# A change to a kernel

A Trainium2 kernel in raw Bass. Each change is traced through the code before it is run; then its result is given, and at the end why.

## The inputs

The reference program's inputs, by name, type and shape:

~~~text
L0_attn_x: float32 [16, 256, 128]
L0_attn_norm_w: float32 [128]
L0_attn_Win: float32 [128, 256]
L0_attn_b_in: float32 [256]
L0_attn_conv_w: float32 [256, 1, 4]
L0_attn_conv_b: float32 [256]
L0_attn_A: float32 [256, 16, 16]
L0_attn_Bm: float32 [256, 16, 1]
L0_attn_Cm: float32 [256, 1, 16]
L0_attn_Wout: float32 [256, 128]
L0_attn_b_out: float32 [128]
L0_ffn_router_w: float32 [128, 64]
L0_ffn_shared_gate_w: float32 [128, 64]
L0_ffn_shared_up_w: float32 [128, 64]
L0_ffn_shared_down_w: float32 [64, 128]
L0_ffn_expert_gate_k: float32 [64, 128, 64]
L0_ffn_expert_up_k: float32 [64, 128, 64]
L0_ffn_expert_down_k: float32 [64, 64, 128]
L1_attn_W_charge: float32 [1, 128]
L1_attn_b_charge: float32 [1]
L1_attn_W_shell: float32 [64, 128]
L1_attn_b_shell: float32 [64]
L1_attn_omega: float32 [32, 64]
L1_attn_rff_bias: float32 [32]
L1_attn_W_combine: float32 [64, 320]
L1_attn_W_v: float32 [128, 128]
L1_attn_b_v: float32 [128]
L1_attn_W_out: float32 [128, 128]
L1_attn_b_out: float32 [128]
L1_attn_log_temp: float32 []
L1_ffn_router_w: float32 [8, 128]
L1_ffn_w1: float32 [128, 1024]
L1_ffn_w2: float32 [1024, 128]
L2_attn_Wq: float32 [128, 128]
L2_attn_Wk: float32 [128, 128]
L2_attn_Wv: float32 [128, 128]
L2_attn_Wp: float32 [128, 128]
L2_attn_bp: float32 [128]
L2_attn_conv_w: float32 [128, 3]
L2_attn_conv_b: float32 [128]
L2_ffn_W1: float32 [4, 128, 512]
L2_ffn_b1: float32 [4, 512]
L2_ffn_W2: float32 [4, 512, 128]
L2_ffn_b2: float32 [4, 128]
L2_ffn_Wu: float32 [128, 1]
L2_ffn_bu: float32 [1]
L3_attn_Wk: float32 [128, 128]
L3_attn_Wv: float32 [128, 128]
L3_attn_Wr: float32 [128, 128]
L3_attn_Wo: float32 [128, 128]
L3_attn_time_decay: float32 [128]
L3_attn_time_first: float32 [128]
L3_attn_mix_k: float32 [1, 1, 128]
L3_attn_mix_v: float32 [1, 1, 128]
L3_attn_mix_r: float32 [1, 1, 128]
L3_ffn_Wg: float32 [8, 128, 128]
L3_ffn_Wu: float32 [8, 128, 128]
L3_ffn_Wd: float32 [8, 128, 128]
L3_ffn_Wr: float32 [128, 8]
L3_ffn_temperature: float32 [1]
~~~

## The kernel

This version passes the check below. Parts that the changes do not touch are left out, as marked.

~~~python
from contextlib import ExitStack
import concourse.bass as bass
from concourse import mybir
F32 = mybir.dt.float32
F32R = mybir.dt.float32r
BF16 = mybir.dt.bfloat16
ALU = mybir.AluOpType
ACT = mybir.ActivationFunctionType
AX_X = mybir.AxisListType.X
P = 128
BATCH, SEQ, D = 16, 256, 128
TOKENS = BATCH * SEQ
TILES = TOKENS // P
GROUP = 512
# ... lines 15 to 19 left out
TAPS = 4
EPS = 1e-5
class Chip:
# ... lines 23 to 25 left out
    def sb(self, name, shape, dt=F32, stack=None):
        return (stack or self.stack).enter_context(self.nc.sbuf_tensor(name, shape, dt))
    def ps(self, name, shape=(P, 512), dt=F32, stack=None):
        return (stack or self.stack).enter_context(self.nc.psum_tensor(name, list(shape), dt))
    def spot(self):
        return (self.nc.sbuf_base + 31) // 32 * 32
    def at(self, name, shape, dt, offset):
        return self.nc.alloc_sbuf_tensor_at(name, shape, dt, offset=offset)
    def sem(self, name, stack=None):
        if stack is None:
            return self.stack.enter_context(self.nc.semaphore(name))
# ... lines 37 to 63 left out
    k.ypsum = k.ps("ypsum")
# ... lines 65 to 69 left out
    def view(t, shift=0):
# ... lines 71 to 92 left out
        self.kind, self.e, self.index = kind, experts, index
        self.logits = 1 if kind == "steps" else experts
class Chain:
    def __init__(self, eng, sem, base):
        self.eng, self.sem, self.base, self.n = eng, sem, base, 0
    def then(self, instruction):
        self.n += 1
        instruction.then_inc(self.sem, 1)
        self.eng.wait_ge(self.sem, self.base + self.n)
# ... lines 102 to 130 left out
class Moe:
    def __init__(self, name, kind, chunks, route, unit, sources, shared=None, load=None):
        self.name, self.kind, self.chunks, self.route = name, kind, chunks, route
        self.sources, self.shared = sources, shared
        self.per_row = 2 if route.e == 64 else 1
        self.masks = route.e // self.per_row
# ... lines 137 to 142 left out
        self.before = k.load_count[:self.slots]
# ... lines 144 to 147 left out
    def wait_load(self, eng, c):
        load = self.load_of(c)
        slot = load % self.slots
        eng.wait_ge(self.loaded[slot], self.before[slot] + 16 * len(self.sources) * (load // self.slots + 1))
    def load(self, sp, lo_split, after=None):
        for at in range(0, self.all, self.step):
            load = self.load_of(at)
            slot = load % self.slots
            if load >= self.slots:
                sp.wait_ge(lo_split, (load - self.slots + 1) * self.step)
            here = slot * self.step
            for i, src in enumerate(self.sources):
                experts, chunks = src.shape[1], self.chunks
# ... lines 161 to 170 left out
        at = c % (self.slots * self.step)
# ... lines 172 to 175 left out
def share_params(k):
# ... lines 177 to 180 left out
    k.b1 = k.sb("ffn2_b1", [P, 16])
    k.b2 = k.sb("ffn2_b2", [4, P])
    first = {"top8": 0, "top2": 64, "steps": 72, "zone": 73}
# ... lines 184 to 236 left out
def events(k, stage, names, stack):
    return {n: k.sem(f"{stage}_{n}", stack) for n in names.split()}
# ... lines 239 to 244 left out
    at = 0
    for name, _ in SPLIT[2:8] if l == 2 else SPLIT[8:]:
# ... lines 247 to 251 left out
def load_attn(k, first_stack):
    io, nc = k.io, k.nc
    sb = k.sb
    raw = {}
# ... lines 256 to 262 left out
    with ExitStack() as early:
# ... lines 264 to 271 left out
        square = ("L1_attn_W_v", "L1_attn_W_out", "L2_attn_Wq", "L2_attn_Wk", "L2_attn_Wv", "L2_attn_Wp",
# ... lines 273 to 301 left out
        ev = events(k, "prep", "in tables act turned copied link pe2 kept", early)
        first, others = loads[:len(square)], loads[len(square):]
# ... lines 304 to 310 left out
        with nc.Block() as block:
            def load_some(eng, half):
                with nc.allow_non_contiguous_dma(reason="a few columns of parameters"):
                    for t, src in first[half::2]:
                        eng.dma_start(t[:, :], src).then_inc(k.params_in, 16)
                    for t, src in others[half::2]:
                        eng.dma_start(t, src).then_inc(ev["in"], 16)
# ... lines 318 to 349 left out
            def _(act):
                act.wait_ge(ev["in"], total)
                act.activation(e0[:, :], raw["log_temp"][:, :], ACT.Abs).then_inc(ev["act"], 1)
# ... lines 353 to 355 left out
                act.activation(e2[:, :], e1[:, :], ACT.Ln, bias=1.0).then_inc(ev["act"], 1)
                act.wait_ge(ev["tables"], 3)
                act.activation(a["decay"][:, :], dist[:, :], ACT.Exp, scale=-0.3 / 10.0).then_inc(ev["act"], 1)
                act.activation(a["w_log"], raw["decay"][:, :], ACT.Exp).then_inc(ev["act"], 1)
# ... lines 360 to 430 left out
def send_masks(k, sp, r):
    rows = k.mask_rows[r.kind]
    for g in range(GROUPS):
        sp.wait_ge(k.masks_done, r.index * GROUPS + g + 1)
        sp.dma_start(rows[:, g * GROUP:(g + 1) * GROUP], k.weights_t[0:r.e, g * GROUP:(g + 1) * GROUP])\
          .then_inc(k.mask_out[g], 16)
    for g in range(GROUPS):
        sp.wait_ge(k.mask_out[g], 16 * (r.index + 1))
class Bank:
    def __init__(self, psum):
        self.psum, self.sem, self.value = psum, None, 0
    def claim(self, pe):
        if self.sem is not None:
            pe.wait_ge(self.sem, self.value)
        return self.psum
    def until(self, sem, value):
        self.sem, self.value = sem, value
class Host:
    def __init__(self, moe, index, first):
        self.moe, self.index, self.first = moe, index, first
        self.kind, self.chunks = moe.kind, moe.all
        self.gated = moe.kind == "gated"
# ... lines 453 to 458 stand in the diff
        return not (self.shared and c == self.chunks - 1)
    def mask_of(self, c):
        return c * self.moe.masks // self.moe.chunks
class Plan:
    def __init__(self, moes):
        self.hosts, self.chunk, self.counted, self.up = [], [], [], []
        for i, moe in enumerate(moes):
            host = Host(moe, i, len(self.chunk))
            self.hosts.append(host)
# ... lines 468 to 474 stand in the diff
        for at, (host, g, c) in enumerate(self.chunk):
            if host.masked(c):
                key = (host.index, g, host.mask_of(c))
                if key not in self.mask_no:
                    m = self.mask_no[key] = len(self.masks)
                    counts[m % MASK_RING] += 16 * host.moe.per_row
                    self.masks.append([key, at, at, counts[m % MASK_RING]])
                self.masks[self.mask_no[key]][2] = at
# ... lines 483 to 499 left out
                    assert self.route[l, g] == seen.get(name, 0), (engine, name, l, g)
                    seen[name] = seen.get(name, 0) + 1
        kept = [s[1:2] + s[3:] for s in self.steps("dve") if s[1] in ("add", "moments") and s[2:4] != ("moe", 3)]
        assert [s[0] for s in kept] == ["add", "moments"] * len(self.norm)
    def place(self, kind, l, g, off):
        host = self.hosts[l if kind == "moe" else l - 1]
        at = host.first + (g + 1) * host.chunks + off
        edge = self.hosts[1].first + 11
        if (kind, l) == ("att", 1) and at >= edge:
            if off < 44:
                return edge + (at - edge) * 0.62 + (4.2 if g == 7 else 0)
            post = self.hosts[1].first + (15, 31)[g - 6]
            return post + off - 44 if off <= 52 else post + 12 + (off - 54) * 0.85
        return at
    def steps(self, engine):
        out = []
        for l in range(4):
            for g in range(GROUPS):
                out += [(self.place("moe", l, g, off), name, "moe", l, g) for off, name in MOE_STEPS[engine]
                        if l < 3 or name in LAST_STEPS]
                if l:
                    out += [(self.place("att", l, g, off), name, "att", l, g) for off, name in ATT_STEPS[l][engine]]
        for l, first, every in SPLIT_AT:
            for c in range(self.hosts[l].chunks):
                if engine in ("act", "dve"):
                    out.append((first + c * every + (engine == "dve"), "split", "moe", l, c))
        if engine == "act":
# ... lines 527 to 532 stand in the diff
SPLIT_AT = ((1, 250, 1), (2, 266, 2), (3, 300, 2))
def post_steps(at):
    return {"pe": ((at + 1, "y_turn"), (at + 6, "x_turn")), "act": ((at + 5, "normalize"), (at + 7, "hi")),
            "dve": ((at + 2, "add"), (at + 3, "moments"), (at + 8, "lo")), "pool": ((at + 4, "rstd"),), "sp": ()}
# ... lines 537 to 565 left out
def flow(k, io, first_at):
# ... lines 567 to 571 left out
    plan = Plan((ffn0(io), ffn1(io), ffn2(io), ffn3(io)))
    hosts = plan.hosts
# ... lines 574 to 576 left out
    with ExitStack() as st:
        sb = lambda name, shape, dt=F32: k.sb(f"flow_{name}", shape, dt, st)
        hi_at = k.spot()
        s.hi = sb("hi", [P, 3, C, P], F32R)
        lo_at = k.spot()
        s.lo = sb("lo", [P, 3, C, P], F32R)
        late = k.at("flow_raw_late", [P, 3, C, P], F32, lo_at)
        for h, first in ((1, 0), (2, 8), (3, 24)):
# ... lines 585 to 588 left out
        s.raw = sb("raw", [P, 3, 4, P])
        first_2_at = k.spot()
        sb("first", [P, 2, GROUP])
        second_at = k.spot()
        sb("second", [P, 1792])
        mask = sb("mask", [P, MASK_RING, GROUP])
        rows = sb("weight_rows", [P, GROUP])
        acts, alo = [], []
        for i in range(A_RING):
# ... lines 598 to 604 stand in the diff
        shell, square = (k.at(f"flow_{n}", [P, GROUP], F32, first_2_at + 2048 * i) for i, n in enumerate(("shell", "square")))
        phisT, phiT = (k.at(f"flow_{n}", [P, GROUP], F32, first_2_at + 2048 * i) for i, n in enumerate(("phisT", "phiT")))
        Z = k.at("flow_Z", [P, GT, 320], F32, second_at)
        ang, turns = (k.at(f"flow_{n}", [P, GT, 64], F32, second_at + 5120 + 1024 * i) for i, n in enumerate(("ang", "turns")))
        pair = k.at("flow_pairs", [P, 2, GT, 64], F32, second_at + 5120)
        L, PT = (k.at(f"flow_{n}", [P, GB, 384], F32, second_at + 3072 * i) for i, n in enumerate(("L", "PT")))
        r2, r, q = sb("r2", [P, GT]), sb("r", [P, GT]), sb("q", [P, GT])
        top, total, inv = sb("top", [P, GB, 2]), sb("total", [P, GB, 2]), sb("inv", [P, GB, 2])
        shift, minus = sb("shift", [P, GT]), sb("minus", [P, 1])
# ... lines 614 to 633 left out
        spot = raw_at + 8192
# ... lines 635 to 639 left out
        rneg, sv, ov, out3, vs = (k.at(f"flow_at3_{n}", [P, GROUP], F32, early[i])
                                  for i, n in enumerate(("rneg", "sv", "ov", "out", "values")))
        b2_rows = [k.at(f"flow_b2_rows{i}", [4, GROUP], F32, early[5 + i]) for i in range(2)]
        pair3 = k.at("flow_zone_pairs", [P, 2, GT, 64], F32, early[7])
        exps = k.at("flow_zone_exps", [P, 2, GT, 8], F32, spot + 3 * 2080 + 2048 + 512)
        o2 = most
        before, after = peak[:, :, 0:SEQ], peak[:, :, 1:SEQ + 1]
        G = [Bank(k.ps(f"flow_G{i}", stack=st)) for i in range(2)]
        U = [Bank(k.ps(f"flow_U{i}", stack=st)) for i in range(2)]
# ... lines 649 to 655 stand in the diff
                    "logits_psum l_copied l_link top_done exp_done p_link p_done p_turned pT_done "
                    "logits aff choose dist zexp parts parts_turned b2_in0 b2_in1 in1 in2 in3 consts2 consts3 rounded2 rounded3 "
                    "q2_psum k2_psum v2_psum low_done kq_exp q2_done k2_done vT2_done k2_turned v2_turned k2_copied v2_copied "
                    "kv_psum kv_done num_psum att_done link2 "
                    "k3_psum v3_psum r3_psum zeros most_done args_done e1_done exps_done rneg_done rexp_done v3_copied "
# ... lines 661 to 666 stand in the diff
            return s.route if l == 0 else hosts[l].moe.route
        def xn_tile(t, g, j, back=0):
            at = (g * GB + j // 2) * PADDED + 1 + j % 2 * P - back
# ... lines 670 to 674 left out
        with nc.Block() as block:
            @block.tensor
            def _(pe):
# ... lines 678 to 704 left out
                def project_1(g):
                    view = lo_hi(k, g)
                    pe.wait_ge(ev["lo"], plan.norm["moe", 0, g] + 1)
# ... lines 708 to 782 left out
                def affinities(l, g):
# ... lines 784 to 786 left out
                    pe.wait_ge(ev["lo"], plan.norm["att", l, g] + 1)
# ... lines 788 to 801 left out
                def project_2(g):
                    view = lo_hi(k, g)
                    pe.wait_ge(ev["lo"], plan.norm["moe", 1, g] + 1)
# ... lines 805 to 844 left out
                def output_2(g):
                    pe.wait_ge(ev["att_done"], g + 1)
                    pe.matmul(B1.psum[:, :], a["wp_t"], att[:, :], start=False, stop=True).then_inc(ev["y_ready"], 1)
                    B1.until(ev["y"], plan.fill["att", 2, g] + 1)
                def project_3(g):
                    view = lo_hi(k, g)
                    pe.wait_ge(ev["lo"], plan.norm["moe", 2, g] + 1)
# ... lines 852 to 869 left out
                def gate_up(at):
# ... lines 871 to 873 left out
                    if g == 0:
                        if not h.masked(c):
                            pe.wait_ge(ev["padded"], 4)
                        pe.wait_ge(ev["lo_split"], split_of[h.index] + c + 1)
                    if h.index and c == 0:
                        pe.wait_ge(ev["lo"], plan.norm["att", h.index, g] + 1)
# ... lines 880 to 904 stand in the diff
                    if name == "y_turn":
                        y_turn(kind, l, g)
                    elif name == "x_turn":
                        x_turn(kind, l, g)
                    elif name == "affinities":
                        affinities(l, g)
                    elif name == "weights":
                        weights(l, g)
# ... lines 913 to 925 stand in the diff
                def split_first(c):
                    s.wait_load(act, c)
                    for raw, hi, _ in s.pieces(c):
                        last = copy(hi, raw)
                    last.then_inc(ev["hi_split"], 1)
# ... lines 931 to 937 stand in the diff
                        last = [key for key, m in plan.fill.items() if m == n - 1][0]
                        act.wait_ge(ev["y_turned"], plan.turn[last] + 1)
                    if kind == "moe":
                        act.wait_ge(ev["down_done"], hosts[l].at(g, 0) + hosts[l].chunks)
                        copy(k.yT[:, :], k.ypsum[:, :]).then_inc(ev["y"], 1)
                    else:
                        act.wait_ge(ev["y_ready"], g + 1)
                        act.activation(k.yT[:, :], B1.psum[:, :], ACT.Identity, bias=a["wp_bias"]).then_inc(ev["y"], 1)
                def normalize(kind, l, g):
                    n = plan.norm[kind, l, g]
                    act.wait_ge(ev["shift"], n + 1)
# ... lines 949 to 954 left out
                def hi(kind, l, g):
                    act.wait_ge(ev["xn_turned"], plan.norm[kind, l, g] + 1)
                    copy(lo_hi(k, g)(k.xh), by_batch(turn_bank(kind, l).psum[:, :])).then_inc(ev["hi"], 1)
# ... lines 958 to 962 left out
                def value_rows(g):
                    if g == 0:
                        act.wait_ge(ev["lo_split"], C)
# ... lines 966 to 972 left out
                def values_1(g):
                    act.wait_ge(ev["v_turned"], g + 1)
                    copy(V[:, :, :], B1.psum[:, :].rearrange("p (j d) -> p j d", j=GT)).then_inc(ev["v_done"], 1)
# ... lines 976 to 978 left out
                def fourier(g):
                    act.wait_ge(ev["phis_turned"], g + 1)
                    copy(phisT[0:64, :], B0.psum[0:64, :]).then_inc(ev["phisT_done"], 1)
                def combine(g, half):
                    for j in (2 * half, 2 * half + 1):
                        act.wait_ge(ev["z_psum"], g * GT + j + 1)
                        copy(Z[:, j, :], (B0 if j % 2 else B1).psum[:, 0:320]).then_inc(ev["z_copied"], 1)
                def features_1(g):
                    act.wait_ge(ev["phi_turned"], g + 1)
                    copy(phiT[0:64, :], B1.psum[0:64, :]).then_inc(ev["phiT_done"], 1)
# ... lines 989 to 995 left out
                def turned(g):
                    for b, bank in enumerate((B0, B1)):
                        act.wait_ge(ev["p_turned"], g * GB + b + 1)
                        copy(PT[:, b, :], bank.psum[:, 0:384]).then_inc(ev["pT_done"], 1)
                def affinities(l, g):
# ... lines 1001 to 1005 left out
                    kw = {2: {"bias": k.bu[:, 0:1]}, 3: {"scale": k.inv_temp[:, 0:1]}}.get(l, {})
                    act.activation(aff[:, :, 0:e], k.turn[:, 0:GT * E].rearrange("p (j e) -> p j e", j=GT)[:, :, 0:e],
                                   ACT.Sigmoid, **kw).then_inc(ev["aff"], 1)
# ... lines 1009 to 1012 left out
                def weights(l, g):
# ... lines 1014 to 1018 left out
                    copy(rows[0:route_of(l).e, :], (B0 if l == 3 else T).psum[0:route_of(l).e, :]).then_inc(k.masks_done, 1)
                def exponentials_2(g):
                    for i, (ex, bank, x) in enumerate(((exk, B3, "k"), (exq, B2, "q"))):
# ... lines 1022 to 1024 left out
                        act.activation(ex[:, :], bank.psum[:, :], ACT.Relu, scale=-1.0).then_inc(ev["low_done"], 1)
# ... lines 1026 to 1028 left out
                    act.activation(vT2[:, :], B1.psum[:, :], ACT.Copy).then_inc(ev["vT2_done"], 1)
                def copies(g):
                    act.wait_ge(ev["k2_turned"], g + 1)
                    act.wait_ge(ev["k2_done"], g + 1)
                    copy(kt[:, :, :], B2.psum[:, :].rearrange("p (j d) -> p j d", j=GT)).then_inc(ev["k2_copied"], 1)
                    act.wait_ge(ev["v2_turned"], g + 1)
                    act.wait_ge(ev["q2_done"], g + 1)
                    copy(vt[:, :, :], B3.psum[:, :].rearrange("p (j d) -> p j d", j=GT)).then_inc(ev["v2_copied"], 1)
                def values_3(g):
# ... lines 1038 to 1040 left out
                    copy(vs[:, :], B1.psum[:, :]).then_inc(ev["v3_copied"], 1)
# ... lines 1042 to 1048 left out
                def consts(l):
                    act.wait_ge(ev[f"consts{l}"], 16)
                    copy((consts2, consts3)[l - 2][:, 0:12 * P], (raw2, raw3)[l - 2][:, 0:12 * P]).then_inc(ev[f"rounded{l}"], 1)
# ... lines 1052 to 1055 left out
                        2: {"exponentials": exponentials_2, "copies": copies},
                        3: {"values": values_3, "exponentials": exponentials_3, "receptance": receptance,
                            "distances": distances}}
                def activate(at):
# ... lines 1060 to 1074 stand in the diff
                    if at >= A_RING:
                        act.wait_ge(ev["down_done"], at - A_RING + 1)
                    copy(ahi[i][:, :], acts[i][:, :]).then_inc(ev["ahi_done"], 1)
                def step(name, kind, l, g):
                    if name == "split":
                        split(l, g)
                    elif name == "consts":
# ... lines 1082 to 1097 left out
                for at in range(plan.end + 16):
                    if at + 2 < C:
                        split_first(at + 2)
                    while steps and steps[0][0] < at + 1:
# ... lines 1102 to 1109 stand in the diff
                    dve.wait_ge(ev["hi_split"], c + 1)
                    for raw, hi, lo in s.pieces(c):
                        last = dve.tensor_tensor(lo, raw, hi.bitcast(F32), ALU.subtract)
                    last.then_inc(ev["lo_split"], 1)
# ... lines 1114 to 1120 stand in the diff
                    x = k.x[:, g * GT:(g + 1) * GT, :]
                    dve.wait_ge(ev["y_turned"], n + 1)
                    dve.tensor_tensor(x, x, turn_bank(kind, l).psum[:, :].rearrange("p (j d) -> p j d", j=GT), ALU.add)\
                       .then_inc(ev["x_done"], 1)
# ... lines 1125 to 1131 left out
                def moments(kind, l, g):
                    n = plan.norm[kind, l, g]
                    dve.wait_ge(ev["stats"], n + 1)
                    if n:
                        dve.wait_ge(ev["shift"], n)
# ... lines 1137 to 1140 left out
                def lo(kind, l, g):
                    view = lo_hi(k, g)
                    dve.wait_ge(ev["hi"], plan.norm[kind, l, g] + 1)
                    dve.tensor_tensor(view(k.xl), by_batch(turn_bank(kind, l).psum[:, :]), view(k.xh).bitcast(F32), ALU.subtract)\
                       .then_inc(ev["lo"], 1)
                def lengths(g):
                    dve.wait_ge(ev["proj_done"], g + 1)
                    dve.tensor_scalar(r2[:, :], B0.psum[:, 132:136], 1e-24, None, ALU.max).then_inc(ev["r2_done"], 1)
# ... lines 1149 to 1292 left out
                def divide_2(g):
# ... lines 1294 to 1297 left out
                    dve.tensor_tensor(att[:, :], B3.psum[:, :], att[:, :], ALU.mult).then_inc(ev["att_done"], 1)
# ... lines 1299 to 1314 left out
                def arguments(g):
# ... lines 1316 to 1318 left out
                    dve.tensor_tensor(s2, K, after, ALU.subtract).then_inc(ev["args_done"], 1)
                def receptance(g):
                    dve.wait_ge(ev["r3_psum"], g + 1)
                    dve.tensor_scalar(rneg[:, :], B1.psum[:, :], -1.0, 80.0, ALU.mult, ALU.min).then_inc(ev["rneg_done"], 1)
# ... lines 1323 to 1343 left out
                def quotient_1(g):
# ... lines 1345 to 1347 left out
                    if g:
                        dve.wait_ge(ev["y_turned"], plan.turn["att", 3, g - 1] + 1)
                    dve.tensor_tensor(out3[:, :], sv[:, :], rneg[:, :], ALU.mult).then_inc(ev["out_done"], 1)
                side = {1: {"lengths": lengths, "angles_0": angles_0, "angles_1": angles_1,
# ... lines 1352 to 1355 left out
                            "choose_0": lambda g: choose_steps(g, True), "choose": lambda g: choose_steps(g, False)},
                        3: {"peaks": peaks_3, "arguments": arguments, "receptance": receptance, "den": den_3, "num": num_3,
                            "quotient_0": quotient_0, "quotient_1": quotient_1,
# ... lines 1359 to 1385 stand in the diff
                    elif name == "add":
                        add(kind, l, g)
                    elif name == "moments":
                        moments(kind, l, g)
                    elif name == "lo":
                        lo(kind, l, g)
# ... lines 1392 to 1395 left out
                steps = plan.steps("dve")
                for at in range(plan.end + 16):
                    if at + 2 < C:
# ... lines 1399 to 1405 stand in the diff
                link = Chain(pool, ev["padded"], 0)
                for part in (s.hi, s.lo):
                    link.then(pool.memset(part[:, 0:2, C - 1, 64:].bitcast(F32), 0.0))
# ... lines 1409 to 1411 left out
                def rstd(kind, l, g):
# ... lines 1413 to 1422 left out
                    pool.tensor_tensor(shift[:, :], k.moments[:, :, 0], k.rstd[:, :], ALU.mult).then_inc(ev["product"], 1)
                    pool.wait_ge(ev["product"], n + 1)
                    pool.tensor_tensor(shift[:, :], shift[:, :], minus[:, 0:1].to_broadcast([P, GT]), ALU.mult)\
                        .then_inc(ev["shift"], 1)
# ... lines 1427 to 1431 left out
                def exponent(g):
                    pool.wait_ge(ev["most_done"], g + 1)
                    pool.tensor_tensor(e1, before, most[:, :, :], ALU.subtract).then_inc(ev["e1_done"], 1)
# ... lines 1435 to 1447 left out
                side = {1: {"lengths": lengths}, 2: {}, 3: {"exponent": exponent, "products": products, "numerator": numerator}}
                def rest(at):
                    i = at % A_RING
# ... lines 1451 to 1456 stand in the diff
                        _, name, kind, l, g = steps.pop(0)
                        if name == "rstd":
# ... lines 1459 to 1466 stand in the diff
                    (h, g, e), _, _, _ = plan.masks[m]
                    moe = hosts[h].moe
# ... lines 1469 to 1478 stand in the diff
                                      [[0, each], [1, GROUP]])
                        sp.dma_start(mask[i * each:(i + 1) * each, m % MASK_RING, :], src).then_inc(mask_in[m % MASK_RING], 16)
                def rows_out(l, g):
# ... lines 1482 to 1484 left out
                    sp.dma_start(k.mask_rows[r.kind][:, g * GROUP:(g + 1) * GROUP], rows[0:r.e, :]).then_inc(k.mask_out[g], 16)
# ... lines 1486 to 1489 left out
                def load_weights(h, freed):
                    moe = hosts[h].moe
                    sp.wait_ge(ev["down_done"], freed)
                    for i, src in enumerate(moe.sources):
                        sp.dma_start(moe.raw[:, i, :, :], src).then_inc(ev[f"in{h}"], 16)
                def load_consts(l, out):
                    if l == 2:
                        sp.wait_ge(ev["down_done"], hosts[0].end)
# ... lines 1498 to 1500 left out
                def load_b2(g):
                    sp.wait_ge(k.mask_out[g], 16 * 3)
                    if g >= 2:
                        sp.wait_ge(ev["down_done"], hosts[2].at(g - 1, 0))
                    else:
                        sp.wait_ge(ev["down_done"], hosts[1].end)
                    sp.dma_start(b2_rows[g % 2][:, :], k.mask_rows["steps"][:, g * GROUP:(g + 1) * GROUP]).then_inc(ev[f"b2_in{g % 2}"], 16)
# ... lines 1508 to 1513 left out
                todo += [(pos, rows_out, (l, g)) for pos, name, _, l, g in plan.steps("sp") if name == "rows"]
                todo += [(pos, store, (g,)) for pos, name, _, l, g in plan.steps("sp") if name == "store" and l == 3]
# ... lines 1516 to 1525 left out
CH, ST = 256, 16
# ... lines 1527 to 1560 left out
        sb = lambda name, shape, dt=F32: k.sb(f"ssm_{name}", shape, dt, st)
        self.bias = sb("bias", [P, TAPS, CH])
        self.mask8, self.mask4 = sb("mask8", [P, PACK]), sb("mask4", [P, QUAD])
        self.first = sb("first", [P, CHUNKS])
        self.before = [sb(f"before_{x}", [P, TAPS - 1, P], F32R) for x in ("hi", "lo")]
# ... lines 1566 to 1569 left out
        self.U = early[:, :].rearrange("p (c j) -> p c j", j=CHUNK)
        self.T0 = early[:, :].rearrange("p (u c j) -> p u c j", c=QUAD, j=CHUNK)
        self.G = self.mix[:, :].rearrange("p (u m) -> p u m", m=P)
# ... lines 1573 to 1587 left out
        self.ev = events(k, "ssm", "a_in a_zero ac_in ac_mul ac_done lc_done bc_in par_in masks bc_turned bc_copied at_turned at_copied squared "
                         "t_copied a_copied k_psum k_copied k_zero zero_out k_out "
                         "shifted stats aggr pool scale_done h_done turned hi lo win_link win_done first bias_done u_psum u_done "
                         "e_dve e_pool g_turned g_copied ut_turned u2_done v_psum v_done h_zero sc_psum sc_done f_done "
                         "t0_in t0_done near_psum y_near y_psum y_done yt_turned yc_act yc_dve", st)
    def carve(self, t):
        at = 0
# ... lines 1595 to 1610 left out
        self.t1, self.rstd, self.t3, self.t4, self.scale, self.gain, self.shift, self.offset = (take(TILES) for _ in range(8))
# ... lines 1612 to 1629 left out
    io, nc, ev = k.io, k.nc, s.ev
# ... lines 1631 to 1672 left out
def scan_tensor(k, s, block):
    ev, bank, A, AT = s.ev, s.bank, s.A, s.AT
    turn = [k.turn, k.ypsum]
    @block.tensor
    def _(pe):
# ... lines 1678 to 1695 left out
        def norm(g):
            pe.wait_ge(ev["h_done"], g + 1)
            if g >= 2:
                pe.wait_ge(ev["lo"], g - 1)
# ... lines 1700 to 1702 left out
        for n in range(ROUNDS):
# ... lines 1704 to 1715 left out
            b0, b1 = bank[2 * (n % 3)], bank[2 * (n % 3) + 1]
# ... lines 1717 to 1723 left out
            last.then_inc(ev["squared"], 1)
        for n in range(ROUNDS - 3, ROUNDS):
            evicted(n)
        pe.wait_ge(ev["lo"], GROUPS)
# ... lines 1728 to 1733 left out
        for i in range(8):
            if i >= 2:
                pe.wait_ge(ev["u_done"], i - 1)
# ... lines 1737 to 1780 left out
        pe.wait_ge(ev["u_done"], 8)
# ... lines 1782 to 1828 left out
        for r in range(16):
            t, first = r // 8, r % 8 * 4
# ... lines 1831 to 1837 left out
def finish_y(s, eng, copy, name, parity):
    for r in range(parity, 16, 2):
        t, first = r // 8, r % 8 * 4
        eng.wait_ge(s.ev["yt_turned"], r + 1)
        out = (s.bank[3], s.bank[4], s.bank[5], s.turn)[r % 4]
        to = s.yc[:, t, :].rearrange("p (q j) -> p q j", j=CHUNK)[:, :, first:first + 4]
        copy(to, out[:, :].rearrange("p (i q) -> p q i", i=4)).then_inc(s.ev[name], 1)
def scan_scalar(k, s, block):
    ev, bank, A, AT = s.ev, s.bank, s.A, s.AT
    @block.scalar
    def _(act):
        copy = lambda out, src: act.activation(out, src, ACT.Copy)
# ... lines 1850 to 1855 left out
        copy(s.ccol, k.turn[:, PACKS:2 * PACKS]).then_inc(ev["bc_copied"], 1)
# ... lines 1857 to 1860 left out
        def norm(g):
# ... lines 1862 to 1865 left out
            for j in range(GT):
                at = g * GT + j
                last = act.activation(s.h[g % 2][:, j, :], k.x[:, at, :], ACT.Identity, scale=s.scale[:, at:at + 1],
                                      bias=s.offset[:, at:at + 1])
            last.then_inc(ev["h_done"], 1)
        def hi(g):
            act.wait_ge(ev["turned"], g + 1)
            copy(by_place(k.xh, g), from_tokens((k.turn, k.ypsum)[g % 2])).then_inc(ev["hi"], 1)
        for n in range(ROUNDS):
# ... lines 1875 to 1878 left out
            act.wait_ge(ev["squared"], n + 1)
# ... lines 1880 to 1882 left out
            copy(AT[:, trio(t), P + more:P + 2 * more], slots(b0, t, P, more)).then_inc(ev["t_copied"], 1)
# ... lines 1884 to 1886 left out
        for i, out in enumerate((k.ypsum, bank[4])):
            act.wait_ge(ev["k_psum"], i + 1)
            copy(s.kernel[i], out[0:PACK, :]).then_inc(ev["k_copied"], 1)
# ... lines 1890 to 1893 left out
        act.wait_ge(ev["u_done"], 8)
# ... lines 1895 to 1898 left out
        for r in range(16):
# ... lines 1900 to 1902 left out
            copy(s.Y[r // 8][:, r % 8 * 16:r % 8 * 16 + 16, :].rearrange("p c j -> p (c j)"),
                 (bank[0], bank[1], bank[2], k.ypsum)[r % 4][:, :]).then_inc(ev["y_near"], 1)
        finish_y(s, act, copy, "yc_act", 0)
def scan_vector(k, s, block):
    ev, bank, A, AT = s.ev, s.bank, s.A, s.AT
    turn = [k.turn, k.ypsum]
    @block.vector
    def _(dve):
# ... lines 1911 to 1914 left out
        dve.tensor_reduce(s.first[:, :], k.ident[:, :].rearrange("p (b n) -> p n b", n=CHUNKS), AX_X, ALU.add)\
           .then_inc(ev["first"], 1)
# ... lines 1917 to 1930 left out
        def rest(g):
            dve.wait_ge(ev["hi"], g + 1)
            dve.tensor_tensor(by_place(k.xl, g), from_tokens(turn[g % 2]), by_place(k.xh, g).bitcast(F32), ALU.subtract)\
               .then_inc(ev["lo"], 1)
        def weights():
# ... lines 1936 to 1942 left out
            dve.tensor_tensor(s.win_lo[:, :, :], s.wraw, s.win_hi[:, :, :].bitcast(F32), ALU.subtract).then_inc(ev["win_done"], 1)
        def shifted():
            dve.wait_ge(ev["lo"], GROUPS)
# ... lines 1946 to 1950 left out
        for n in range(ROUNDS):
            level, t = divmod(n, TRIS)
            more = 1 << level
            dve.wait_ge(ev["squared"], n + 1)
            b1 = bank[2 * (n % 3) + 1]
            dve.tensor_copy(A[:, trio(t), P + more:P + 2 * more], slots(b1, t, P, more))
            dve.tensor_copy(A[:, trio(t), 0:P], slots(b1, t, 0, P)).then_inc(ev["a_copied"], 1)
# ... lines 1958 to 1972 left out
        dve.wait_ge(ev["masks"], 1)
# ... lines 1974 to 1980 left out
        for i in range(8):
            dve.wait_ge(ev["u_psum"], i + 1)
            bias = s.bias[:, 0:1, :].to_broadcast([P, TAPS, CH]) if i else s.bias[:, :, :]
            dve.tensor_tensor(s.U[:, :, CHUNK - 4 - 4 * i:CHUNK - 4 * i],
                              s.wide[i % 2][:, :].rearrange("p (j c) -> p c j", j=4), bias.rearrange("p j c -> p c j"),
                              ALU.add).then_inc(ev["u_done"], 1)
# ... lines 1987 to 2013 left out
        for r in range(16):
            dve.wait_ge(ev["y_psum"], r + 1)
            y = s.Y[r // 8][:, r % 8 * 16:r % 8 * 16 + 16, :].rearrange("p c j -> p (c j)")
            dve.tensor_tensor(y, y, (bank[0], bank[1], bank[2], k.ypsum)[r % 4][:, :], ALU.add).then_inc(ev["y_done"], 1)
# ... lines 2018 to 2022 left out
def scan_gpsimd(k, s, block):
    ev, A = s.ev, s.A
    @block.gpsimd
    def _(pool):
# ... lines 2027 to 2038 left out
        pool.memset(k.tick2[:, :], 0.0).then_inc(ev["masks"], 1)
# ... lines 2040 to 2060 left out
        pool.wait_ge(ev["first"], 1)
# ... lines 2062 to 2070 left out
        pool.tensor_tensor(s.bias[:, :, :], s.diff, all4(s.sums[:, 0, :]), ALU.add).then_inc(ev["bias_done"], 1)
# ... lines 2072 to 2086 left out
def project(k, s, route):
    nc = k.nc
    E = route.e
    with ExitStack() as st:
        sb = lambda name, shape, dt=F32: k.sb(f"proj_{name}", shape, dt, st)
# ... lines 2092 to 2094 left out
        shift, minus = sb("shift", [P, GT]), sb("minus", [P, 1])
# ... lines 2096 to 2098 left out
        ev = events(k, "proj", "pads out x stats moments var rstd product shift xn xn_turned hi lo logits aff top link parts parts_turned", st)
# ... lines 2100 to 2106 left out
        with nc.Block() as block:
            @block.tensor
            def _(pe):
# ... lines 2110 to 2118 left out
                def turn(g):
                    pe.wait_ge(ev["xn"], g + 1)
                    if g >= 2:
                        pe.wait_ge(ev["lo"], g - 1)
# ... lines 2123 to 2125 left out
                def affinities(g):
                    pe.wait_ge(ev["lo"], g + 1)
# ... lines 2128 to 2147 left out
            def _(act):
# ... lines 2149 to 2166 left out
                def hi(g):
# ... lines 2168 to 2177 left out
            def _(dve):
# ... lines 2179 to 2195 left out
                def lo(g):
# ... lines 2197 to 2274 left out
~~~

## The check

Each version is built for the chip and then run in the instruction-level simulator with its race detector on. The run must end, and the outputs must be finite and agree with the reference within bounds. A version can fail by a data race, a semaphore race, a deadlock, NaN or inf, wrong values, a read of memory that it has not written, or a refusal by the build. The simulator fills memory that was never written with NaN and refuses most reads of bytes that still belong to an earlier tile.

## Change 1, to the kernel above

~~~diff
--- before.py
+++ after.py
@@ -453,6 +453,7 @@
         self.n_down = len(moe.sources) - 1
         self.end = first + GROUPS * self.chunks
         self.shared = moe.shared is not None
+        self.direct = index > 0
     def at(self, g, c):
         return self.first + g * self.chunks + c
     def masked(self, c):
@@ -468,7 +469,7 @@
             for g in range(GROUPS):
                 for c in range(host.chunks):
                     self.chunk.append((host, g, c))
-                    self.counted.append((self.counted[-1] if self.counted else 0) + (host.kind != "relu"))
+                    self.counted.append((self.counted[-1] if self.counted else 0) + host.gated)
                     self.up.append((self.up[-1] if self.up else 0) + host.gated)
         self.end = len(self.chunk)
         self.masks, self.mask_no, counts = [], {}, [0] * MASK_RING
@@ -527,6 +528,7 @@
             out += [(self.hosts[1].first + 11, "consts", "att", 2, 0), (self.hosts[1].first + 60, "consts", "att", 3, 0)]
         return sorted(out, key=lambda s: s[0])
 MASK_RING, A_RING, DOWN_LAG, MASK_AHEAD = 5, 4, 3, 5
+B_RING, DIRECT_LAG = 8, 5
 NORM_STEPS = ("y_turn", "x_turn", "normalize", "hi", "add", "moments", "lo", "rstd")
 ROUTE_STEPS = ("affinities", "weights", "choose")
 LAST_STEPS = ("y", "y_turn", "add", "store")
@@ -598,7 +600,11 @@
             at = k.spot()
             acts.append(sb(f"a{i}", [P, GROUP]))
             alo.append(k.at(f"flow_alo{i}", [P, GROUP], F32R, at))
-        ahi = [sb(f"ahi{i}", [P, GROUP], F32R) for i in range(A_RING)]
+        ahi, ahi_at = [], []
+        for i in range(A_RING):
+            ahi_at.append(k.spot())
+            ahi.append(sb(f"ahi{i}", [P, GROUP], F32R))
+        B = acts + [k.at(f"flow_b{i}", [P, GROUP], F32, at) for i, at in enumerate(ahi_at)]
         VT = k.at("flow_VT", [P, GROUP], F32, raw_at)
         phis, phi = (k.at(f"flow_{n}", [P, GT, 64], F32, raw_at + 1024 * i) for i, n in enumerate(("phis", "phi")))
         V = k.at("flow_V", [P, GT, D], F32, raw_at + 2048)
@@ -649,7 +655,7 @@
         B0, B1 = (Bank(k.ps(f"flow_side{i}", stack=st)) for i in range(2))
         B2, B3 = U
         T = Bank(k.turn)
-        ev = events(k, "flow", "padded hi_split lo_split g_done u_done r_done t_done a_done ahi_done alo_done down_done "
+        ev = events(k, "flow", "padded hi_split lo_split g_done u_done r_done square weighted t_done a_done ahi_done alo_done down_done "
                     "y y_ready y_turned x_done stats moments var rstd product shift xn xn_turned hi lo minus stored "
                     "shell_psum v_psum shell_done vT_done proj_done v_turned r2_done r_len_done q_done v_done proj_used ang_link "
                     "ang_done phis_done phis_turned phisT_done z_psum z_copied phi_link phi_done phi_turned phiT_done "
@@ -661,6 +667,22 @@
                     "sv_done num_done o1_done out_done link3 pool3", st)
         mask_in = [k.sem(f"flow_mask_in{i}", st) for i in range(MASK_RING)]
         split_of = {0: 0, 1: C, 2: C + 8, 3: C + 24}
+        first = hosts[1].first
+        def wait_filled(eng, at):
+            if plan.chunk[at][0].gated:
+                eng.wait_ge(ev["a_done"], plan.up[at])
+            else:
+                eng.wait_ge(ev["weighted"], at - first + 1)
+        def mask_of(eng, at):
+            h, g, c = plan.chunk[at]
+            m = plan.mask_no[h.index, g, h.mask_of(c)]
+            if plan.masks[m][1] == at:
+                eng.wait_ge(mask_in[m % MASK_RING], plan.masks[m][3])
+            return mask[:, m % MASK_RING, :]
+        def wait_slot(eng, at):
+            eng.wait_ge(ev["down_done"], at - B_RING + 1 if at >= first + B_RING else first - A_RING + at % A_RING + 1)
+        def b_tile(at):
+            return B[(at - first) % B_RING]
         def turn_bank(kind, l):
             return T if kind == "moe" or l == 1 else (B0, B1)[l - 2]
         def route_of(l):
@@ -880,25 +902,33 @@
                     gate = G[at % 2]
                     out = gate.claim(pe)
                     mm3(pe, out[:, :], h.moe.hi[:, 0, c, :], h.moe.lo[:, 0, c, :], xh, xl).then_inc(ev["g_done"], 1)
+                    if h.direct:
+                        gate.until(ev["r_done"], at + 1)
+                    else:
+                        gate.until(ev["t_done"], plan.counted[at])
                     if h.gated:
-                        gate.until(ev["t_done"], plan.counted[at])
                         up = U[at % 2]
                         out = up.claim(pe)
                         mm3(pe, out[:, :], h.moe.hi[:, 1, c, :], h.moe.lo[:, 1, c, :], xh, xl).then_inc(ev["u_done"], 1)
-                        up.until(ev["a_done"], at + 1)
-                    else:
-                        gate.until(ev["a_done"], at + 1)
+                        up.until(ev["a_done"], plan.up[at])
                 def down(at):
                     h, g, c = plan.chunk[at]
                     i = at % A_RING
-                    pe.wait_ge(ev["ahi_done"], at + 1)
-                    pe.wait_ge(ev["alo_done"], at + 1)
+                    if h.direct:
+                        wait_filled(pe, at)
+                    else:
+                        pe.wait_ge(ev["ahi_done"], at + 1)
+                        pe.wait_ge(ev["alo_done"], at + 1)
                     if c == 0 and at:
                         before, bg, _ = plan.chunk[at - 1]
                         pe.wait_ge(ev["y"], plan.fill["moe", before.index, bg] + 1)
                     if h.kind == "relu" and c == h.chunks - 2:
                         pe.wait_ge(ev[f"b2_in{g % 2}"], 16 * (g // 2 + 1))
                         pe.matmul(k.ypsum[:, :], k.b2[:, :], b2_rows[g % 2][:, :], start=False, stop=False)
+                    if h.direct:
+                        pe.matmul(k.ypsum[:, :], h.moe.raw[:, h.n_down, c, :], b_tile(at)[:, :],
+                                  start=(c == 0), stop=(c == h.chunks - 1)).then_inc(ev["down_done"], 1)
+                        return
                     mm3(pe, k.ypsum[:, :], h.moe.hi[:, h.n_down, c, :], h.moe.lo[:, h.n_down, c, :], ahi[i][:, :], alo[i][:, :],
                         start=(c == 0), stop=(c == h.chunks - 1)).then_inc(ev["down_done"], 1)
                 def step(name, kind, l, g):
@@ -913,13 +943,14 @@
                     else:
                         side[l][name](g)
                 steps = plan.steps("pe")
+                downs = [(at + (DIRECT_LAG if h.direct else DOWN_LAG), at) for at, (h, _, _) in enumerate(plan.chunk)]
                 for at in range(plan.end + 16):
                     while steps and steps[0][0] < at + 1:
                         step(*steps.pop(0)[1:])
                     if at < plan.end:
                         gate_up(at)
-                    if 0 <= at - DOWN_LAG < plan.end:
-                        down(at - DOWN_LAG)
+                    while downs and downs[0][0] <= at:
+                        down(downs.pop(0)[1])
             @block.scalar
             def _(act):
                 copy = lambda out, src: act.activation(out, src, ACT.Copy)
@@ -931,7 +962,8 @@
                 def split(h, c):
                     moe = hosts[h].moe
                     act.wait_ge(ev[f"in{h}"], 16 * len(moe.sources))
-                    copy(moe.hi[:, :, c, :], moe.raw[:, :, c, :]).then_inc(ev["hi_split"], 1)
+                    n = len(moe.sources) - 1
+                    copy(moe.hi[:, 0:n, c, :], moe.raw[:, 0:n, c, :]).then_inc(ev["hi_split"], 1)
                 def y(kind, l, g):
                     n = plan.fill[kind, l, g]
                     if n:
@@ -1060,15 +1092,19 @@
                     h, g, c = plan.chunk[at]
                     act.wait_ge(ev["g_done"], at + 1)
                     gate = G[at % 2].psum[:, :]
-                    if not h.masked(c):
+                    if h.direct:
+                        how = ACT.Silu if h.gated else ACT.Relu
+                        kw = {"bias": k.b1[:, c:c + 1]} if h.kind == "relu" else {}
+                        wait_slot(act, at)
+                        act.activation(b_tile(at)[:, :], gate, how, **kw).then_inc(ev["r_done"], 1)
+                    elif not h.masked(c):
                         act.wait_ge(ev["down_done"], at - A_RING + 1)
                         act.activation(acts[at % A_RING][:, :], gate, ACT.Silu).then_inc(ev["r_done"], 1)
-                    elif h.gated:
+                    else:
                         act.activation(gate, gate, ACT.Silu).then_inc(ev["r_done"], 1)
-                    elif h.kind == "relu":
-                        act.activation(gate, gate, ACT.Relu, bias=k.b1[:, c:c + 1]).then_inc(ev["r_done"], 1)
-                    else:
-                        act.activation(gate, gate, ACT.Relu).then_inc(ev["r_done"], 1)
+                def squared(at):
+                    act.wait_ge(ev["r_done"], at + 1)
+                    act.activation(b_tile(at)[:, :], b_tile(at)[:, :], ACT.Square).then_inc(ev["square"], 1)
                 def rounded(at):
                     i = at % A_RING
                     act.wait_ge(ev["a_done"], at + 1)
@@ -1102,8 +1138,10 @@
                         step(*steps.pop(0)[1:])
                     if at < plan.end:
                         activate(at)
-                    if 0 <= at - 1 < plan.end:
+                    if at and at - 1 < first:
                         rounded(at - 1)
+                    elif at - 1 < hosts[1].end:
+                        squared(at - 1)
             @block.vector
             def _(dve):
                 def split_first(c):
@@ -1114,7 +1152,8 @@
                 def split(h, c):
                     moe = hosts[h].moe
                     dve.wait_ge(ev["hi_split"], split_of[h] + c + 1)
-                    dve.tensor_tensor(moe.lo[:, :, c, :], moe.raw[:, :, c, :], moe.hi[:, :, c, :].bitcast(F32), ALU.subtract)\
+                    n = len(moe.sources) - 1
+                    dve.tensor_tensor(moe.lo[:, 0:n, c, :], moe.raw[:, 0:n, c, :], moe.hi[:, 0:n, c, :].bitcast(F32), ALU.subtract)\
                        .then_inc(ev["lo_split"], 1)
                 def add(kind, l, g):
                     n = plan.turn[kind, l, g]
@@ -1359,27 +1398,22 @@
                             "choose_0": lambda g: choose_zone(g, True), "choose": lambda g: choose_zone(g, False)}}
                 def scale(at):
                     h, g, c = plan.chunk[at]
-                    out = acts[at % A_RING][:, :]
-                    gate = G[at % 2].psum[:, :]
+                    out = b_tile(at)[:, :] if h.direct else acts[at % A_RING][:, :]
                     if h.masked(c):
-                        m = plan.mask_no[h.index, g, h.mask_of(c)]
-                        weight = mask[:, m % MASK_RING, :]
-                        if plan.masks[m][1] == at:
-                            dve.wait_ge(mask_in[m % MASK_RING], plan.masks[m][3])
+                        weight = mask_of(dve, at)
                     dve.wait_ge(ev["r_done"], at + 1)
-                    if h.masked(c) and at >= A_RING:
-                        dve.wait_ge(ev["down_done"], at - A_RING + 1)
-                    if h.kind == "relu":
-                        dve.tensor_tensor(out, gate, weight, ALU.mult).then_inc(ev["a_done"], 1)
-                        return
-                    if h.masked(c):
-                        dve.tensor_tensor(out, gate, weight, ALU.mult).then_inc(ev["t_done"], 1)
-                        dve.wait_ge(ev["t_done"], plan.counted[at])
+                    if h.direct:
+                        dve.tensor_tensor(out, out, weight, ALU.mult).then_inc(ev["t_done"], 1)
+                    elif h.masked(c):
+                        if at >= A_RING:
+                            dve.wait_ge(ev["down_done"], at - A_RING + 1)
+                        dve.tensor_tensor(out, G[at % 2].psum[:, :], weight, ALU.mult).then_inc(ev["t_done"], 1)
                     else:
                         dve.memset(k.tick[:, :], 0.0).then_inc(ev["t_done"], 1)
-                    if h.gated:
-                        dve.wait_ge(ev["u_done"], plan.up[at])
-                    dve.tensor_tensor(out, U[at % 2].psum[:, :] if h.gated else gate, out, ALU.mult).then_inc(ev["a_done"], 1)
+                    if h.masked(c):
+                        dve.wait_ge(ev["t_done"], plan.counted[at])
+                    dve.wait_ge(ev["u_done"], plan.up[at])
+                    dve.tensor_tensor(out, U[at % 2].psum[:, :], out, ALU.mult).then_inc(ev["a_done"], 1)
                 def step(name, kind, l, g):
                     if name == "split":
                         split(l, g)
@@ -1399,7 +1433,7 @@
                         split_first(at + 2)
                     while steps and steps[0][0] < at + 1:
                         step(*steps.pop(0)[1:])
-                    if at < plan.end:
+                    if at < plan.end and plan.chunk[at][0].gated:
                         scale(at)
             @block.gpsimd
             def _(pool):
@@ -1451,6 +1485,13 @@
                     pool.wait_ge(ev["ahi_done"], at + 1)
                     pool.tensor_tensor(alo[i][:, :], acts[i][:, :], ahi[i][:, :].bitcast(F32), ALU.subtract)\
                         .then_inc(ev["alo_done"], 1)
+                def weighted(at):
+                    weight = mask_of(pool, at)
+                    if plan.chunk[at][0].kind == "relu":
+                        pool.wait_ge(ev["r_done"], at + 1)
+                    else:
+                        pool.wait_ge(ev["square"], at - first + 1)
+                    pool.tensor_tensor(b_tile(at)[:, :], b_tile(at)[:, :], weight, ALU.mult).then_inc(ev["weighted"], 1)
                 steps = plan.steps("pool")
                 for at in range(plan.end + 16):
                     while steps and steps[0][0] < at + 1:
@@ -1459,8 +1500,10 @@
                             rstd(kind, l, g)
                         else:
                             side[l][name](g)
-                    if 0 <= at - 1 < plan.end:
+                    if at and at - 1 < first:
                         rest(at - 1)
+                    elif at and at - 1 < hosts[2].end:
+                        weighted(at - 1)
             @block.sync
             def _(sp):
                 def load_mask(m):
@@ -1469,10 +1512,10 @@
                     sp.wait_ge(k.mask_out[g], 16 * (h + 1))
                     if m >= MASK_RING:
                         used = plan.masks[m - MASK_RING][2]
-                        if plan.chunk[used][0].kind == "relu":
-                            sp.wait_ge(ev["a_done"], used + 1)
+                        if plan.chunk[used][0].gated:
+                            sp.wait_ge(ev["t_done"], plan.counted[used])
                         else:
-                            sp.wait_ge(ev["t_done"], plan.counted[used])
+                            sp.wait_ge(ev["weighted"], used - first + 1)
                     each = P // moe.per_row
                     for i in range(moe.per_row):
                         src = bass.AP(k.mask_rows[route_of(h).kind].tensor, (moe.per_row * e + i) * TOKENS + g * GROUP,
~~~

### Trace

1. The hunks in order.
 - `Host` gains `self.direct = index > 0`.
 - `counted` now adds `host.gated`.
 - `B_RING, DIRECT_LAG = 8, 5` are new.
 - `ahi_at` records offsets, and `B` is the four `acts` plus four F32 views `flow_b{i}` over the `ahi` tiles.
 - Events `square` and `weighted` are new.
 - The helpers `wait_filled`, `mask_of`, `wait_slot` and `b_tile` are new.
 - PE: `gate.until` and `up.until` change, `down` gets a direct branch with one fp32 matmul from `h.moe.raw`, and `downs` becomes a queue.
 - ACT: `split` covers `0:n`, `activate` writes `b_tile`, `squared` is new, and the loop tail picks `rounded` or `squared`.
 - DVE: `split` covers `0:n`, and `scale` runs only for gated chunks.
 - Pool: `weighted` is new, and its loop tail changes.
 - SP: the wait before a mask slot is reused changes.

2. Counts first. `scale` runs only where `plan.chunk[at][0].gated`, and each run increments `t_done` once and `a_done` once. `counted[at]` and `up[at]` both add `host.gated`, so `gate.until(ev["t_done"], plan.counted[at])` and `up.until(ev["a_done"], plan.up[at])` match what is incremented. For host 0, `up[at]` is `at + 1`, so `rounded`'s `act.wait_ge(ev["a_done"], at + 1)` still holds. `r_done` rises once per chunk in `activate`, so `gate.until(ev["r_done"], at + 1)` frees a G bank after ACT's only read of it. These counts agree.

3. Is a slot reused too early? The group index goes up to 7 (`(15, 31)[g - 6]`, `g == 7`), so `first` is 8 times C and is divisible by both 4 and 8. At `at = first`, `wait_slot` asks for `first - 4 + 0 + 1`, the down of chunk `first - 4`, which was the last reader of `acts[0]`/`alo0`. At `first + 5`, `b_tile` is `B[5]`, which is `ahi[1]`, and the wait is `first - 4 + 1 + 1`, the last reader of `ahi[1]`. At `first + 8`, the wait is `first + 1`, the down of chunk `first`, the former owner of `B[0]`. The line `at - B_RING + 1 if at >= first + B_RING` closes this for chunks from `first` on.

4. Does the wait depend on a matmul that PE issues later? `down(at - 8)` leaves the queue at PE iteration `at - 3`, ahead of `gate_up(at)`. At the seam, chunk `first - 1` is popped at `first + 2` and chunk `first` at `first + 5`. The order is kept and the loop runs to `plan.end + 16`. No cycle is visible here.

5. Are the raw down weights alive when PE reads `h.moe.raw[:, h.n_down, c, :]`? The lines that place `raw`, `hi` and `lo` for hosts 1 to 3 are left out. `late` sits at `lo_at`, so raw and lo share a region, and both splits now stop at `0:n`, below `n_down`. PE waited on `lo_split` in `gate_up`, DVE on `hi_split` and ACT on `in{h}`, so the load precedes the read. The operands are both F32 in SBUF and the output is fp32 PSUM. No printed line contradicts it.

6. The ACT loop tail is next:
 `if at and at - 1 < first:` / `rounded(at - 1)` / `elif at - 1 < hosts[1].end:` / `squared(at - 1)`.
 - At `at = 1`, the first condition holds and `rounded(0)` runs.
 - At a middle trip, `at = first + 1`, the first condition fails because `first < first` is false, and `squared(first)` runs.
 - At `at = hosts[1].end + 1`, neither runs.
 - At `at = 0`, `at and ...` is false because `at` is 0. The `elif` then tests `-1 < hosts[1].end`, which is true, so `squared(-1)` is emitted.
 The removed line `if 0 <= at - 1 < plan.end` excluded this trip. Pool's tail says `elif at and at - 1 < hosts[2].end`, so Pool does skip it.

7. What does `squared(-1)` do? `act.wait_ge(ev["r_done"], 0)` is met at once. `b_tile(-1)` is `B[(-1 - first) % 8]`, which is `B[7]`, the view `flow_b3` over `ahi[3]`. ACT then runs `ACT.Square` with that tile as input and output. Who has written it by then? `ahi[3]` is first written by `rounded(3)`, at ACT iteration 4. `B[7]` as a direct tile is first written by `activate(first + 7)`. Neither precedes iteration 0, and no printed line of `flow` clears `ahi` or the B views. The input is therefore either never-written SBUF, filled with NaN, or bytes left by a tile of an earlier stage. Either is a read of memory this tile has not written. The instruction is emitted unconditionally and no semaphore can hold it back past iteration 0, so every schedule meets it.

8. Does the stray instruction do more later? It increments `square` once too often. `weighted(first)` waits for `square >= at - first + 1 = 1`, which the stray increment already satisfies. Pool's multiply on `B[0]` is then unordered with ACT's Square of the same tile. For each chunk of host 1, Pool waits one Square short, and that is a data race. It lies some 8C chunks after the bad read, so it comes second.

9. The remaining places. The relu host waits on `r_done >= at + 1` in `weighted`, which covers ACT's write. `weighted` counts `at - first + 1` over hosts 1 and 2 without a gap, and `wait_filled` and `load_mask` use the same number. Pool's operands are all SBUF: the Trainium skill's PSUM page bars GpSimd from PSUM, and neither `b_tile` nor `mask` is there. Gated `scale` for host 3 waits on `t_done` between its two multiplies on `out`, which the skill's VectorE page requires for a read-after-write on that engine. The stray increment is the only disagreement found in the counts.

10. Weighing. The stray `squared(-1)` reads `ahi[3]` at ACT's first trip, before any write to it, on every schedule. The race through `square` would follow only if the run survived that. NaN is another face of the same read, should the bytes be fresh and the read let through. The forecast is a refused read of unwritten or stale memory at the start of `flow`.

Verdict before the run: it reads memory that it has not written, or goes out of bounds (chance of passing: 3 in 100).

### Result

The version read memory that it had not written, or went out of bounds.

~~~text
RuntimeError: Attempt to read data for sbuf tensor flow_b3_3920 (id: 147) accessed memory that's uninitialized
~~~

## Trying a fix

Step 6 found it: at trip 0 the added `elif at - 1 < hosts[1].end:` lets `squared(-1)` through. Its tile is `B[7]`, named `flow_b3`, which the message reports as `flow_b3_3920` (id 147) read while uninitialized. Pool's matching tail already carries `at and`, so only ACT's needs it.

~~~diff
--- before.py
+++ after.py
@@ -1141,5 +1141,5 @@
                     if at and at - 1 < first:
                         rounded(at - 1)
-                    elif at - 1 < hosts[1].end:
+                    elif at and at - 1 < hosts[1].end:
                         squared(at - 1)
             @block.vector
~~~

With `at and`, trip 0 emits neither helper, and `squared` runs exactly for chunks `first` to `hosts[1].end - 1`. `square` then equals `at - first + 1`, as `weighted` expects, so the later race closes too. The patch adds no storage and no wait. What remains is hidden: `DIRECT_LAG` moves the last down of a group later against the left-out `MOE_STEPS`, and the raw down weights now live longer than left-out load positions may allow. The printed counts agree. Chance of passing: 85 in 100.

The patched version deadlocked.

~~~text
DeadlockException: Deadlock detected!
simulate(): machine quiescent with 15 timeline(s) still parked — deadlock:
  Core 0: ACT waits for PE, PE waits for ACT.
  Core 0: ACT is stuck at I-13444 (Activation, kernel.py:956): flow_down_done (Sem160) is 271 and must be >= 272. PE I-8271 (Matmult, kernel.py:929) would add 1, but comes 8 instructions after I-8261, where PE is stuck
~~~

### A second try, on top of the first

The stray read is gone; it had hidden a deadlock. The parked ACT line 956 is the `copy` lambda. With 33 chunks per group in host 0, which the numbers make likely, `first` is 264, so 272 is `hosts[1].at(0, 0) + hosts[1].chunks`, what `y` awaits for host 1's first group. The missing increment is `down(271)` at line 929. `DIRECT_LAG = 5` puts it in PE trip 276, behind that trip's steps and `gate_up(276)`, which needs `r_done >= 275` from `activate(274)`. ACT likely sits in `y` ahead of that call; a `y_turn` in PE's trip would close the same circle. The old lag issued it in trip 274. A repair can issue direct downs earlier. Moving `y` would touch the left-out step tables, so the lag is the place; 3 restores the order those tables passed with.

~~~diff
--- before.py
+++ after.py
@@ -529,5 +529,5 @@
         return sorted(out, key=lambda s: s[0])
 MASK_RING, A_RING, DOWN_LAG, MASK_AHEAD = 5, 4, 3, 5
-B_RING, DIRECT_LAG = 8, 5
+B_RING, DIRECT_LAG = 8, 3
 NORM_STEPS = ("y_turn", "x_turn", "normalize", "hi", "add", "moments", "lo", "rstd")
 ROUTE_STEPS = ("affinities", "weights", "choose")
~~~

`down(271)` now leaves at PE trip 274, where `gate_up(274)` needs only `r_done >= 273`. It waits for Square and `weighted` of chunk 271, both at trip 272, where `rounded` and `rest` stood before, so the engines keep an order that already passed. Ring waits, direct fp32 downs and the ring of eight stay. The remaining risks are hidden: a raw tile overwritten before its down, or values outside the bounds. Chance of passing: 83 in 100.

The patched version passed the check.

The last run confirms that the simulated run ends, with outputs within bounds (on a chip it was not run). Both faults are cured; `DIRECT_LAG = 3` gives up the two extra trips before a direct down. Where `y` sits and the 33 chunks were inferred past left-out lines. So was the PE instruction that closes the circle: the message gives its number, I-8261, but not its line. "Moving `y` would touch the left-out step tables" is false: `place` is printed and sets every `MOE_STEPS` position, so a shift there is the other place.

## Why change 1 failed

The rule, no read before a write, comes from the check; `if 0 <= at - 1 < plan.end:` protected the trip before.

On a chip the junk Square itself would be overwritten, but the surplus count lets `weighted` pass one Square early, so Pool's multiply can overlap ACT's Square of the same tile. The code settles that this is harmful (not run).

The second fault has its own rule, which follows from the code: each engine issues in order, so a wait must not need an increment that its engine has queued behind an instruction which waits, directly or through other engines, for the first engine's later work. Before the change every down left the loop at `at - DOWN_LAG`, three trips after its chunk, and the step positions passed with that. The change moved the direct downs two trips later and left `place` as it was.

The trace in hindsight. Steps 6 and 7 decided the first message. Step 7's alternative, bytes of an earlier tile, is settled: the message says uninitialized. Step 8's race was not reached, and the patched version lacks it, since the extra increment is gone. Step 4 followed only the ring's wait, `down(at - 8)`, and left the side steps untraced; its "No cycle is visible here" missed the wait for a group's last down, on which the second run stopped. `MOE_STEPS` is left out, but that wait and the later lag are in print and called for a check of the positions. Step 5 rested on left-out placement lines; the passing run brought no complaint about the raw down weights.

To carry over. When a loop-tail guard such as `0 <= at - 1` is split into `if`/`elif` branches, run trip 0 through every branch: a lower bound kept in the first branch does not protect the second, and a stray trip also shifts any semaphore count it increments. When a lag grows, retrace every step that waits for the delayed instruction, not only the ring it feeds.
